# A change to a kernel

A Trainium2 kernel in raw Bass. Each change is traced through the code before it is run; then its result is given, and at the end why.

## The inputs

From the reference program:

~~~python
kernel_name = 'mk_early_fusion_d1_tok_img256_r4_ef3f9c'
~~~

The reference program's inputs, by name, type and shape:

~~~text
x: float32 [64, 64, 64, 1]
txt: float32 [64, 32, 64]
L0_tok_p_w: float32 [32, 3]
L0_tok_p_b: float32 [32]
L0_tok_fw: float32 [4, 2, 32, 32, 12, 12, 2]
L0_tok_w1_w: float32 [4, 32, 32]
L0_tok_w1_b: float32 [4, 32]
L0_tok_w2_w: float32 [4, 32, 32]
L0_tok_w2_b: float32 [4, 32]
L0_tok_q1_w: float32 [4, 32]
L0_tok_q1_b: float32 [4]
L0_tok_q2_w: float32 [1, 4]
L0_tok_q2_b: float32 [1]
L0_ffn_Wg: float32 [64, 8]
L0_ffn_bg: float32 [8]
L0_ffn_bias: float32 [8]
L0_ffn_W1: float32 [8, 64, 128]
L0_ffn_b1: float32 [8, 128]
L0_ffn_W2: float32 [8, 128, 64]
L0_ffn_b2: float32 [8, 64]
~~~

## The kernel

This version passes the check below. Parts that the changes do not touch are left out, as marked.

~~~python
from contextlib import ExitStack
import numpy as np
import concourse.bass as bass
from concourse import mybir
ALU = mybir.AluOpType
ACT = mybir.ActivationFunctionType
AX = mybir.AxisListType
F32 = mybir.dt.float32
F16 = mybir.dt.float16
P = 128
B = 64
S = 64
C = 32
L = 4
MODES = 12
KX = 2 * MODES
MID = 4
OCT = 8
NOCT = C // OCT
N = OCT * B
XP = 16
CH = MODES * B
HC = CH // 2
TXT = 32
SEQ = S + TXT
D = 64
NT = 48
E = 8
HID = 128
# ... lines 30 to 72 left out
def paced(eng, first, lo, hi, last, step):
    for k in range(first, lo):
        step(k, k % 2, k // 2)
    with eng.Fori(lo // 2, hi // 2) as i:
        for p in range(2):
            step(i * 2 + p, p, i)
    for k in range(hi, last):
        step(k, k % 2, k // 2)
def paced4(eng, lo, hi, last, step):
    for k in range(lo):
        step(k, k % 4, k // 2)
    with eng.Fori(0, (hi - lo) // 4) as i:
        for n in range(lo, lo + 4):
            step(i * 4 + n, n % 4, i * 2 + n // 2)
    for k in range(hi, last):
        step(k, k % 4, k // 2)
def wait_alone(eng, sem, value, passed):
    eng.wait_ge(sem, value)
    if not isinstance(value, int):
        eng.sem_inc(passed, 1)
def inside(k, lo, hi):
    return not isinstance(k, int) or lo <= k < hi
def operator_stage(nc, A, scratch, tokens_out):
    with ExitStack() as ctx:
        def sb(name, shape, dt=F32):
            return ctx.enter_context(nc.sbuf_tensor(name, shape, dt))
        def sem(name):
            return ctx.enter_context(nc.semaphore(name))
        TT = 5
# ... lines 102 to 143 left out
        ps = ctx.enter_context(nc.psum_tensor("ps", [P, 8, 512], F32))
# ... lines 145 to 149 left out
        def ea(g):
            return tab[:, T_EA + P * g:T_EA + P * (g + 1)]
        def by_octet(ap):
            return ap.rearrange("p (c o b) -> p o c b", c=16, o=OCT)
        def octets_of(ap):
            return ap.rearrange("p (o c b) -> p o c b", c=16, o=OCT)
        d1, d2 = tab[:, T_D1:T_D1 + 64], tab[:, T_D2:T_D2 + 64]
        ident, bmask = tab[:, T_ID:T_ID + P], tab[:, T_BM:T_BM + 16]
        scale, unscale = scl[:, 4:5], scl[:, 5:6]
        const_ld, zeroed, x_ld = sem("const_ld"), sem("zeroed"), sem("x_ld")
        sp_passed, pool_passed, pe_passed = sem("sp_passed"), sem("pool_passed"), sem("pe_passed")
# ... lines 161 to 178 left out
        NCONST = 9 + 4 * 3
        z_d, u_d, t_d, r_d = (scratch[n] for n in ("z", "u", "t", "r"))
        def prime(eng, *sems):
            for s in sems:
                eng.sem_inc(s, 1)
        block = ctx.enter_context(nc.Block())
        def layers(eng, octets, spectral, epilogue):
            spectral(0, True)
            with eng.Fori(0, L - 1) as l:
                octets(l, True)
                spectral(l + 1, False)
            octets(L - 1, False)
            epilogue()
        def in_layer(eng, main):
            main(0, True, False)
            with eng.Fori(1, NOCT - 1) as n:
                main(n, True, True)
            main(NOCT - 1, False, True)
        def register(*values):
            return not all(isinstance(v, int) for v in values)
        def new_modes_store(eng, m, j, g, new_modes, passed):
            wait_alone(eng, x_ev[j % 2], m * 3 + j // 2 + 1, passed)
            dst = new_modes[:, :, 64 * (2 * j + g):64 * (2 * j + g) + 64].rearrange("o k b -> k o b")
            eng.dma_start(dst, rr[64 * g:64 * g + 48, j % 2, :].rearrange("p (o b) -> p o b", o=OCT)
                          ).then_inc(r_st[g][j % 2], 16)
        def z_store(eng, l, c, q, h, passed):
            wait_alone(eng, zo_ev, l * MODES + c + 1, passed)
            for ri in range(2):
                row = 64 * h + 32 * ri
                eng.dma_start(z_d[c + (KX * ri + MODES * h), :, :, :].rearrange("y o b -> o y b"),
                              zo[row:row + 32, q, :].rearrange("p (y b) -> p y b", b=B)).then_inc(z_st[h][q], 16)
        A_STEPS = MODES // 2
        T_PARTS = ((0, 8), (8, 12), (12, 16))
        X_STEPS = {14: (0,), 15: (1, 2), 16: (3, 4), 17: (5,)}
        @block.sync
        def _(sp):
            prime(sp, *u_st)
            def const(dst, src):
                sp.dma_start(dst, src).then_inc(const_ld, 16)
            const(tab[:, :], A["table"][:, 0:T_SEL])
            sp.dma_start(xs, A["xt"]).then_inc(x_ld, 16)
# ... lines 220 to 233 left out
            def t_store(m, n, part):
                k0, k1 = T_PARTS[part]
                wait_alone(sp, y_ev, m * XP + k1, sp_passed)
                for g in range(2):
                    for x2 in range(2):
                        row, x0 = 64 * g + 24 * x2, 4 * k0 + 2 * g + x2
                        dst = t_d[bass.ds(n * S + x0, k1 - k0, 4), :, :, :].rearrange("k r y n -> (r y) k n")
                        sp.dma_start(dst, half[row:row + 24, k0:k1, :]).then_inc(t_st[part], 16)
            def tt_load(m, n, j):
                if j == 0:
                    for stored in t_st:
                        wait_alone(sp, stored, m * 64 + 64, sp_passed)
                if j == TT or (j == 0 and (register(m) or m > 0)):
                    wait_alone(sp, x_mm, m * 6 + (1 if j == TT else 0), sp_passed)
                for ri in range(2):
                    sp.dma_start(tt[64 * ri:64 * ri + 64, j % TT, :, :],
                                 t_d[bass.ds(n * S, S), ri, 2 * j:2 * j + 2, :]).then_inc(tt_ld[j % TT], 16)
# ... lines 251 to 260 left out
            def spectral(l, first):
                def w_load(c, q):
                    sp.dma_start(wch[:, q, :], A["fwt"][l, :, c, :]).then_inc(w_ld[q], 16)
                def rs_load(c, q):
                    for h in range(2):
                        for ri in range(2):
                            row, n = 64 * h + 32 * ri, (OCT if first else C)
                            src = r_d[0:n, KX * ri + MODES * h + c, :]
                            sp.dma_start(rs[row:row + n, q, :], src).then_inc(rs_ld[q], 16)
                def load(c, q, i):
                    if isinstance(c, int) and c < 4:
                        rs_load(c, q)
                    elif inside(c, 4, MODES):
                        wait_alone(sp, w2_mm, l * MODES + c - 3, sp_passed)
                        rs_load(c, q)
                        wait_alone(sp, mix_mm, l * MODES + c - 3, sp_passed)
                        w_load(c, q)
                    if inside(c, 4, MODES + 4):
                        z_store(sp, l, c - 4, q, 1, sp_passed)
# ... lines 280 to 284 left out
            def octets(l, forward):
                def u_store(n, bt, src=None):
                    m = l * NOCT + n
                    wait_alone(sp, a_lo, m * MODES + 2 * bt + 2 + 1, sp_passed)
                    sp.dma_start(u_d[bass.ds(n * P, P), :, 2 * bt:2 * bt + 2, :],
                                 u[:, bt % 2, :, :, :] if src is None else src).then_inc(u_st[bt % 2], 16)
                def field_load(n, b, first):
                    m = l * NOCT + n
# ... lines 293 to 297 left out
                    for x2 in range(2):
                        for ri in range(2):
                            row, x0 = 48 * x2 + 24 * ri, n * P + S * ri + 32 * b + x2
                            src = u_d[bass.ds(x0, 16, 2), :, :, :].rearrange("x s y n -> (s y) x n")
                            dst = f16[row:row + 24, 8 * b:8 * b + 8, :, :].rearrange("p k g n -> p (k g) n")
                            sp.dma_start(dst, src).then_inc(ut_ld[b], 16)
                def main(n, more, after):
                    m = l * NOCT + n
# ... lines 306 to 320 left out
                        def r_store(j):
                            new_modes_store(sp, m, j, 1, r_d[bass.ds((n - 1) * OCT, OCT)], sp_passed)
# ... lines 323 to 348 left out
            def epilogue():
                for k0 in (0, XP // 2):
                    sp.wait_ge(h_ev, k0 + XP // 2)
                    for b in range(4):
                        sp.dma_start(tokens_out[k0:k0 + XP // 2, :, b, :].rearrange("k c (a y) -> a (k c) y", y=32),
                                     half[b:b + 29:4, k0:k0 + XP // 2, :].rearrange("p k n -> p (k n)").rearrange(
                                         "p (m y) -> p m y", y=32)).then_inc(h_st, 16)
                sp.wait_ge(h_st, 16 * 8)
            layers(sp, octets, spectral, epilogue)
        @block.gpsimd
        def _(pool):
# ... lines 360 to 371 left out
            def spectral(l, first):
                def step(c, q, i):
                    z_store(pool, l, c, q, 0, pool_passed)
                paced4(pool, 4, 12, MODES, step)
            def octets(l, forward):
                def zt_load(n, stored=()):
                    wait_alone(pool, a_mm, (l * NOCT + n) * MODES + 1, pool_passed)
                    pool.dma_start(zt[48:49, 0, :], A["b1w"][bass.ds(l, 1), bass.ds(n * N, N)]).then_inc(zt_ld, 16)
                    for s in stored:
                        wait_alone(pool, s, l * 96 + 96, pool_passed)
                    src = z_d[:, :, bass.ds(n * OCT, OCT), :].rearrange("k (i g) o b -> g k i (o b)", g=2)
                    for g in range(2):
                        pool.dma_start(zt[64 * g:64 * g + 48, :, :], src[g]).then_inc(zt_ld, 16)
                zt_load(0, z_st[0] + z_st[1])
                with pool.Fori(1, NOCT) as n:
# ... lines 387 to 392 left out
        def forward_x_evac(on, m, j):
            eng = nc.scalar if on == 0 else nc.vector
            if j % 2 == on:
                eng.wait_ge(x_mm, m * 6 + j + 1)
                if register(m) or m > 0 or j >= 2:
                    for g in range(2):
                        eng.wait_ge(r_st[g][on], m * 48 + 16 * (j // 2))
                copy = nc.scalar.copy if on == 0 else nc.vector.tensor_copy
                copy(rr[:, on, :], ps_a[on]).then_inc(x_ev[on], 1)
        @block.scalar
        def _(act):
            prime(act, a_hi)
            def high_half(m, ky, q, to=None, banks=ps_a):
                act.wait_ge(a_mm, m * MODES + ky + 1 + 1)
                if to is None:
                    act.wait_ge(u_st[q // 2], m * 48 + ((ky - q) * 4 + 1))
                    to = u[:, q // 2, :, :, :]
                nc.scalar.activation(to[:, 0, q % 2, :], banks[ky % len(banks)], ACT.Copy, scale=scale).then_inc(a_hi, 1)
            def main(m, ob, forward, more, after):
                def step(k, q, i):
                    p = q % 2
                    if inside(k, 0, XP):
# ... lines 415 to 419 left out
                        for g in range(2):
                            if ob is None:
                                rc = by_octet(r[:, p, g, :])
                                nc.scalar.copy(rc[:, 0], xs[:, bass.ds(k * 2 + g, 1), :].rearrange(
                                    "p x (c b) -> p (x c) b", b=4))
                                nc.scalar.activation(rc[:, 1], rc[:, 3], ACT.Copy,
                                                     scale=tab[:, bass.ds(k * 2 + (T_GX + g), 1)]).then_inc(r_ok[g], 1)
                            else:
                                act.wait_ge(b_mm, (ob * XP + k) * 2 + g + 1 + 1)
                                nc.scalar.activation(by_octet(r[:, p, g, :]), octets_of(ps_b[p][g]), ACT.Relu,
                                                     scale=unscale).then_inc(r_ok[g], 1)
                    if forward and inside(k, 1, XP + 1):
                        act.wait_ge(y_mm, m * XP + k)
                        if isinstance(k, int) and k in (1, 5) and (register(m) or m > 0):
                            for stored in (t_st[0:1] if k == 1 else t_st[1:]):
                                act.wait_ge(stored, m * 64)
                        nc.scalar.copy(octets_of(half[:, k - 1, :]), by_octet(ps_f)).then_inc(y_ev, 1)
                    if more and isinstance(k, int) and k < A_STEPS:
                        for ky in (2 * k, 2 * k + 1):
# ... lines 439 to 449 left out
            def spectral(l, first):
                def step(c, q, i):
                    p = q % 2
                    if inside(c, 1, MODES + 1):
                        act.wait_ge(f_new, (l * MODES + c) * 2)
                        nc.scalar.copy(spec[:, c - 1, :], fst[:, 1 - p, :]).then_inc(f_cp, 1)
                        act.wait_ge(mix_mm, l * MODES + c)
                        if register(l, c) or c >= 3:
                            act.wait_ge(w1_mm, l * MODES + c - 2)
                        nc.scalar.copy(zc[:, 1 - p, :].rearrange("p (a n) -> p a n", a=2), ps_mix).then_inc(zc_ev, 1)
                    if inside(c, 0, MODES):
                        act.wait_ge(w_ld[q], l * 48 + ((c - q) * 4 + 16))
# ... lines 462 to 465 left out
            def octets(l, forward):
                act.wait_ge(scale_ok, l + 1)
                for ky in range(MODES):
                    high_half(l * NOCT, ky, ky % 4, u_first[ky // 2], ps_first)
                in_layer(act, lambda n, more, after:
                         main(l * NOCT + n + 1, l * NOCT + n, forward, more, after and forward))
                if forward:
                    for j in range(6):
                        forward_x_evac(0, l * NOCT + NOCT, j)
            def epilogue():
                act.wait_ge(qb_ok, 1)
                act.wait_ge(q_ad, (1 + L * NOCT) * XP)
                def step(k, p, i):
                    nc.scalar.activation(qacc[:, k, :], qacc[:, k, :], ACT.Relu, bias=qb[:, 0:1]).then_inc(q_act, 1)
                paced(act, 0, 0, XP, XP, step)
            layers(act, octets, spectral, epilogue)
        @block.vector
        def _(dve):
# ... lines 484 to 507 left out
            for i in range(1 + L * NOCT):
                cols = wg[:, 0, 0:OCT] if i == 0 else wg[:, 1 + (i - 1) // NOCT, (i - 1) % NOCT * OCT:(i - 1) % NOCT * OCT + OCT]
                v.tensor_copy(wrep[:, P * i:P * i + P].rearrange("p (a o b) -> p a o b", a=4, b=4),
                              cols[:, None, :, None].broadcast_to([C, 4, OCT, 4]))
            v.tensor_copy(q1rep.rearrange("p (a o b) -> p a o b", a=4, b=4),
                          q1t[:, None, :, None].broadcast_to([C, 4, MID, 4])).then_inc(b_ok, 1)
# ... lines 514 to 524 left out
            def low_half(m, ky, q, to=None, banks=ps_a):
                dve.wait_ge(a_hi, m * MODES + ky + 1 + 1)
                to = u[:, q // 2, :, :, :] if to is None else to
                v.scalar_tensor_tensor(out=to[:, 1, q % 2, :], in0=banks[ky % len(banks)], scalar=scale,
                                       in1=to[:, 0, q % 2, :], op0=ALU.mult, op1=ALU.subtract).then_inc(a_lo, 1)
            def main(m, ob, forward, more, after):
# ... lines 531 to 561 left out
            def scale_of_layer(l):
                done = [0]
                def then(ins):
                    done[0] += 1
                    ins.then_inc(peak_ok, 1)
                    dve.wait_ge(peak_ok, l * 7 + done[0])
# ... lines 568 to 576 left out
                then(v.tensor_scalar(unscale, scl[:, 3:4], 2.0 ** -24, None, ALU.mult))
                then(v.tensor_scalar(scale, scl[:, 6:7], 2.0 ** 14, None, ALU.mult))
                dve.sem_inc(scale_ok, 1)
            def spectral(l, first):
# ... lines 581 to 610 left out
            def octets(l, forward):
                for ky in range(MODES):
                    low_half(l * NOCT, ky, ky % 4, u_first[ky // 2], ps_first)
                in_layer(dve, lambda n, more, after:
                         main(l * NOCT + n + 1, l * NOCT + n, forward, more, after and forward))
                if forward:
                    for j in range(6):
                        forward_x_evac(1, l * NOCT + NOCT, j)
            def epilogue():
                def step(k, p, i):
                    dve.wait_ge(q2_mm, k + 1)
                    v.tensor_scalar(half[0:32, k, :], ps_a[p][0:32, :], q2b[:, 0:1], None, ALU.add).then_inc(h_ev, 1)
                paced(dve, 0, 0, XP, XP, step)
            layers(dve, octets, spectral, epilogue)
        @block.tensor
        def _(pe):
            prime(pe, a_mm, b_mm)
            mm = nc.tensor.matmul
            pe.wait_ge(const_ld, 16 * NCONST)
            pe.wait_ge(b_ok, 7)
# ... lines 631 to 639 left out
            def stage_a(m, ky, banks=ps_a):
                pe.wait_ge(a_lo, m * MODES + max(ky + 1 - len(banks), 0) + 1)
                mm(banks[ky % len(banks)], ea(ky % 2), zt[:, ky // 2, :], start=True, stop=True).then_inc(a_mm, 1)
            def forward_x(m, j, adone):
                if j < 2 and (register(adone) or adone > 0):
                    pe.wait_ge(a_lo, adone * MODES + j)
                pe.wait_ge(tt_ld[j % TT], m * (64 if j % TT == 0 else 32) + 32 * (j // TT) + 32)
                if register(m) or m > 0 or j >= 2:
                    pe.wait_ge(x_ev[j % 2], m * 3 + j // 2)
                for g in range(2):
                    last = mm(ps_a[j % 2][64 * g:64 * g + 64, :], d2, tt[:, j % TT, g, :], start=True, stop=True)
                last.then_inc(x_mm, 1)
# ... lines 652 to 692 left out
            def start_a(m, gdone):
                pe.wait_ge(zt_ld, m * (16 * 3) + 16 * 3)
                for par in range(2):
                    pe.wait_ge(x_ev[par], gdone * 3)
# ... lines 697 to 699 left out
            def spectral(l, first):
# ... lines 701 to 706 left out
                def step(c, q, i):
# ... lines 708 to 715 left out
                    if inside(c, 1, MODES + 1):
# ... lines 717 to 721 left out
                        for ky in range(MODES):
                            for h in range(2):
                                rows = slice(64 * h, 64 * h + 64)
                                last = mm(ps_mix[rows, ky // 6, B * (ky % 6):B * (ky % 6) + B],
                                          wch[rows, (q - 1) % 4, 64 * ky:64 * ky + 64], fst[rows, 1 - p, B * ky:B * ky + B],
# ... lines 727 to 731 left out
                            pe.wait_ge(zo_ev, l * MODES + c - 2)
                        for a in range(2):
                            last = mm(ps_w1[:, a, :], w1s[:, :], zc[:, p, HC * a:HC * a + HC], start=True, stop=True)
                        last.then_inc(w1_mm, 1)
                paced4(pe, 4, 12, 14, step)
                pe.wait_ge(peak_ok, l * 7 + 2)
                nc.tensor.transpose(ps_a[0][0:1, 0:P], scl[:, 0:1], ident).then_inc(row_mm, 1)
                pe.wait_ge(one_ok, l + 1)
                mm(ps_a[1][:, 0:1], ones[:, :], scl[0:1, 1:2], start=True, stop=True).then_inc(all_mm, 1)
            def octets(l, forward):
                pe.wait_ge(f_new, l * (2 * MODES) + 2 * MODES)
                pe.wait_ge(zc_ev, l * MODES + MODES)
                pe.wait_ge(zo_ev, l * MODES + MODES)
                pe.wait_ge(scale_ok, l + 1)
                start_a(l * NOCT, l * NOCT + 1)
                for ky in range(MODES):
                    stage_a(l * NOCT, ky, ps_first)
                in_layer(pe, lambda n, more, after:
                         main(l * NOCT + n + 1, l * NOCT + n, forward, more, after and forward, not after))
                if forward:
                    for j in range(6):
                        forward_x(l * NOCT + NOCT, j, l * NOCT + NOCT)
            def epilogue():
                def step(k, p, i):
                    if not isinstance(k, int) or k >= 2:
                        pe.wait_ge(h_ev, k - 1)
                    pe.wait_ge(q_act, k + 1)
                    mm(ps_a[p][0:32, :], q2m[:, :], qacc[:, k, :], start=True, stop=True).then_inc(q2_mm, 1)
                paced(pe, 0, 2, XP, XP, step)
            layers(pe, octets, spectral, epilogue)
def token_stage(nc, A, h_d, out):
    with ExitStack() as ctx:
        def sb(name, shape, dt=F32):
            return ctx.enter_context(nc.sbuf_tensor(name, shape, dt))
        def sem(name):
            return ctx.enter_context(nc.semaphore(name))
        NG = NT // 4
        HALVES = slice(0, NT // 2), slice(NT // 2, NT)
        NC = NT // 8
        SCALE = 256.0
        WSCALE = 1024.0
        tok = sb("tok", [P, NT, D])
        f = sb("f", [P, NT, D])
        att = sb("att", [P, NT, D])
        tmp = sb("tmp", [P, NT, D])
        z = att
        fhl = sb("fhl", [P, 3, NT, 2, D], F16)
        x = sb("x", [P, 3, NT * P], F16)
        zhl, zx = fhl[:, 0, :, :, :], x[:, 0, :]
        fj = sb("fj", [P, 2, D])
        e = sb("e", [P, 2, 1024])
        ot = sb("ot", [P, 512])
        rs = sb("rsum", [P, NT, NC])
        st = sb("st", [P, 8, NT])
        idt = sb("idt", [P, P])
        idh = sb("idh", [P, P], F16)
        self32 = sb("self32", [P, E * P])
        sel = sb("sel", [P, E * P], F16)
        w1 = sb("w1", [P, E, HID])
        w1h = sb("w1h", [P, 2, E, HID], F16)
        w2 = sb("w2", [P, E, D])
        wgt = sb("wgt", [P, E])
        wgh = sb("wgh", [P, 2, E], F16)
        wscl = sb("wscl", [P, 8])
        ones = sb("ones_tok", [1, P])
        b1 = sb("b1", [P, E])
        b2 = sb("b2", [P, 2, P])
        bgb = sb("bgb", [P, 2, E])
        order = sb("order", [P, E])
        lg = sb("lg", [P, NT, E])
        cw = sb("cw", [P, NT, E])
        pick = sb("pick", [P, 2, NT, E])
        wt32 = sb("wt32", [P, NT * P])
        wth = sb("wth", [P, NT * P], F16)
        wscale, wunscale = wscl[:, 5:6], wscl[:, 6:7]
        hb = e[:, :, :].rearrange("p a (b n) -> p a b n", b=2)
        hw = sb("hw", [P, 2, 2, 512])
        ps = ctx.enter_context(nc.psum_tensor("ps_tok", [P, 8, 512], F32))
        ld, small, chain, rooted = sem("ld"), sem("small"), sem("chain"), sem("rooted")
        sp_passed = sem("sp_passed_tok")
        to_root, root_ok = sem("to_root"), sem("root_ok")
        to_square, square_ok = sem("to_square"), sem("square_ok")
        peak_ok, row_mm, one_ok, all_mm, w1_ok = (sem(n) for n in (
            "wpeak_ok", "wrow_mm", "wone_ok", "wall_mm", "w1_ok"))
        idh_ok, split_ok = sem("idh_ok"), sem("split_ok")
        p_mm, p_ev = sem("p_mm"), [sem("p_ev0"), sem("p_ev1")]
        s_mm, exp_ok, fj_ok, pv_mm = (sem(n) for n in ("s_mm", "exp_ok", "fj_ok", "pv_mm"))
        ot_ok, ot_mm, att_ok = (sem(n) for n in ("ot_ok", "ot_mm", "att_ok"))
        zt_ok = [sem("zt_ok0"), sem("zt_ok1")]
        z_ok, zt_mm, lg_mm, cw_ok, wt_mm, wt_ok = (sem(n) for n in (
            "z_ok", "zt_mm", "lg_mm", "cw_ok", "wt_mm", "wt_ok"))
        h_mm, h_ok, wb_mm, hw_ok, y_mm, y_ok, yt_mm, o_ok, o_st = (sem(n) for n in (
            "th_mm", "th_ok", "wb_mm", "hw_ok", "ty_mm", "ty_ok", "yt_mm", "o_ok", "o_st"))
        N_LD, N_SMALL = 10, 11
        def prime(eng, *sems):
            for s in sems:
                eng.sem_inc(s, 1)
        block = ctx.enter_context(nc.Block())
        @block.sync
        def _(sp):
            tv = A["txt"].rearrange("b s d -> b (s d)")
            tf = tok[:, :, :].rearrange("p t d -> p (t d)")
            for b in range(4):
                sp.dma_start(tf[2 * b:2 * b + 121:8, :].rearrange("p (k n) -> p k n", k=12),
                             h_d[0:12, :, b, :].rearrange("k c n -> c k n")).then_inc(ld, 16)
                sp.dma_start(tf[2 * b + 1:2 * b + 122:8, 0:16 * D].rearrange("p (k n) -> p k n", k=4),
                             h_d[12:16, :, b, :].rearrange("k c n -> c k n")).then_inc(ld, 16)
            sp.dma_start(tf[1:P:2, 16 * D:], tv).then_inc(ld, 16)
            sp.dma_start(idt[:, :], A["table"][:, T_ID:T_ID + P]).then_inc(ld, 16)
            sp.wait_ge(rooted, 1)
            for dst, src in (
                    (self32[:, :], A["table"][:, T_SEL:T_END]),
                    (w1[0:64, :, :], A["ew1"].rearrange("e c h -> c e h")),
                    (w1[64:P, :, :], A["ew1"].rearrange("e c h -> c e h")),
                    (w2[:, :, :], A["ew2"].rearrange("e h c -> h e c")),
                    (wgt[0:64, :], A["wg"]), (wgt[64:P, :], A["wg"]),
                    (b1[:, :], A["eb1"]), (b2[0:E, 0, 0:D], A["eb2"]), (b2[0:E, 1, D:], A["eb2"]),
                    (bgb[:, 0, :], A["bg"]), (bgb[:, 1, :], A["bias"])):
                sp.dma_start(dst, src).then_inc(small, 16)
            ov = out.rearrange("b (r t) d -> (b r) (t d)", r=2)
            with sp.Fori(0, NC) as q:
                wait_alone(sp, o_ok, q + 1 + 1, sp_passed)
                sp.dma_start(ov[:, bass.ds(q * 8 * D, 8 * D)], tok[:, bass.ds(q * 8, 8), :].rearrange("p t d -> p (t d)")
                             ).then_inc(o_st, 16)
            sp.wait_ge(o_st, 16 * NC)
        @block.gpsimd
        def _(pool):
            g = nc.gpsimd
            g.memset(b2[:, :, :], 0.0)
            g.memset(wt32[:, :], 0.0)
            g.memset(wth[:, :], 0.0).then_inc(rooted, 1)
        def wide(col, n=D):
            return col[:, :, None].broadcast_to([P, col.shape[1], n])
        @block.vector
        def _(dve):
            prime(dve, ot_ok, att_ok, hw_ok, y_ok, o_ok)
            v = nc.vector
            done = [0]
            def then(ins):
                done[0] += 1
                ins.then_inc(chain, 1)
                dve.wait_ge(chain, done[0])
            n_root = [0]
            def root(ins):
                n_root[0] += 1
                ins.then_inc(to_root, 1)
            def center(src, dst, T):
                then(v.tensor_reduce(st[:, 0, T], src[:, T, :], AX.X, ALU.add))
                then(v.tensor_scalar(st[:, 0, T], st[:, 0, T], 1.0 / D, None, ALU.mult))
                v.tensor_tensor(dst[:, T, :], src[:, T, :], wide(st[:, 0, T]), ALU.subtract).then_inc(to_square, 1)
            n_square = [0]
            def squares(T):
                n_square[0] += 1
                dve.wait_ge(square_ok, n_square[0])
                return v.tensor_reduce(st[:, 1, T], tmp[:, T, :], AX.X, ALU.add)
            def variance(T):
                then(squares(T))
                root(v.tensor_scalar(st[:, 2, T], st[:, 1, T], 1.0 / D, 1e-5, ALU.mult, ALU.add))
            dve.wait_ge(ld, 16 * N_LD)
            v.tensor_copy(idh[:, :], idt[:, :]).then_inc(idh_ok, 1)
            for T in HALVES:
                center(tok, f, T)
            for T in HALVES:
                variance(T)
            for half, T in enumerate(HALVES):
                dve.wait_ge(root_ok, half + 1)
                then(v.reciprocal(st[:, 3, T], st[:, 2, T]))
                then(v.tensor_tensor(st[:, 4, T], st[:, 1, T], st[:, 3, T], ALU.mult))
                then(v.tensor_scalar(st[:, 4, T], st[:, 4, T], 1e-12, None, ALU.max))
# ... lines 901 to 911 left out
            for i in range(E):
                v.memset(order[:, i:i + 1], float(E - i))
            with dve.Fori(NG // 4, NG // 2) as i:
                dve.wait_ge(p_mm, i * 2 + 2)
                v.tensor_copy(x[:, :, bass.ds(i * 1024 + 512, 512)], ps[:, 3:6, :]).then_inc(p_ev[1], 1)
# ... lines 917 to 924 left out
                v.tensor_reduce(wscl[0:1, 3:4], ps[0:1, 7, 0:P], AX.X, ALU.max).then_inc(one_ok, 1)
                dve.wait_ge(all_mm, 1)
                then(v.tensor_scalar(wscl[:, 1:2], ps[:, 7, P:P + 1], 2.0 ** -60, None, ALU.max))
                then(v.tensor_scalar(wscl[:, 2:3].bitcast(mybir.dt.int32), wscl[:, 1:2].bitcast(mybir.dt.int32),
                                     0x7F800000, None, ALU.bitwise_and))
                then(v.reciprocal(wscl[:, 4:5], wscl[:, 2:3]))
                then(v.tensor_scalar(wunscale, wscl[:, 2:3], 2.0 ** -14 / SCALE, None, ALU.mult))
                then(v.tensor_scalar(wscale, wscl[:, 4:5], 2.0 ** 14, None, ALU.mult))
                for w, wh in ((w1[:, :, :], w1h), (wgt[:, :], wgh)):
                    then(v.tensor_scalar(wh[:, 0], w, wscale, None, ALU.mult))
                    v.scalar_tensor_tensor(out=wh[:, 1], in0=w, scalar=wscale, in1=wh[:, 0],
                                           op0=ALU.mult, op1=ALU.subtract).then_inc(w1_ok, 1)
            scale_of_weights()
            with dve.Fori(0, NC) as ci:
                def step(j, p, i):
                    if not (isinstance(j, int) and j < 2):
                        dve.wait_ge(pv_mm, ci * NT + j - 1)
                    else:
                        dve.wait_ge(att_ok, ci + 1)
                    v.tensor_copy(fj[:, p, :], f[:, bass.ds(j, 1), :].rearrange("p t d -> p (t d)")
                                  ).then_inc(fj_ok, 1)
                paced(dve, 0, 2, NT, NT, step)
                dve.wait_ge(pv_mm, ci * NT + NT)
                v.tensor_copy(ot[:, :], ps[:, 4, :]).then_inc(ot_ok, 1)
                dve.wait_ge(ot_mm, ci + 1)
                v.tensor_copy(att[:, bass.ds(ci * 8, 8), :].rearrange("p (h s) d -> p s h d", h=2),
                              ps[:, 5, :].rearrange("p (s h d) -> p s h d", s=4, h=2)).then_inc(att_ok, 1)
            dve.wait_ge(exp_ok, NC * NT + 1)
            dve.wait_ge(att_ok, NC + 1)
            then(v.tensor_reduce(st[:, 4, :], rs[:, :, :], AX.X, ALU.add))
            then(v.reciprocal(st[:, 5, :], st[:, 4, :]))
            then(v.tensor_scalar(st[:, 5, :], st[:, 5, :], 1.0 - 0.8, None, ALU.mult))
            for T in HALVES:
                then(v.tensor_tensor(att[:, T, :], att[:, T, :], wide(st[:, 5, T]), ALU.mult))
                v.scalar_tensor_tensor(out=att[:, T, :], in0=f[:, T, :], scalar=0.8, in1=att[:, T, :],
                                       op0=ALU.mult, op1=ALU.add).then_inc(to_square, 1)
            for T in HALVES:
                root(squares(T))
            for half, T in enumerate(HALVES):
                dve.wait_ge(root_ok, 2 + half + 1)
                then(v.tensor_scalar(st[:, 4, T], st[:, 1, T], 1e-12, None, ALU.max))
                then(v.reciprocal(st[:, 5, T], st[:, 4, T]))
                then(v.tensor_tensor(att[:, T, :], att[:, T, :], wide(st[:, 5, T]), ALU.mult))
                then(v.tensor_tensor(tok[:, T, :], tok[:, T, :], att[:, T, :], ALU.add))
                center(tok, z, T)
            for T in HALVES:
                variance(T)
            for half, T in enumerate(HALVES):
                dve.wait_ge(root_ok, 4 + half + 1)
                then(v.reciprocal(st[:, 3, T], st[:, 2, T]))
                then(v.tensor_tensor(z[:, T, :], z[:, T, :], wide(st[:, 3, T]), ALU.mult))
                then(v.tensor_scalar(zhl[:, T, 0, :], z[:, T, :], SCALE, None, ALU.mult))
                v.scalar_tensor_tensor(out=zhl[:, T, 1, :], in0=z[:, T, :], scalar=SCALE, in1=zhl[:, T, 0, :],
                                       op0=ALU.mult, op1=ALU.subtract).then_inc(z_ok, 1)
            for i in range(NG // 2 + 1, NG, 2):
                dve.wait_ge(zt_mm, i + 1)
                v.tensor_copy(zx[:, 512 * i:512 * i + 512], ps[:, i % 2, :]).then_inc(zt_ok[1], 1)
            then(v.tensor_tensor(bgb[:, 0, :], bgb[:, 0, :], bgb[:, 1, :], ALU.add))
            dve.wait_ge(lg_mm, 1)
            then(v.scalar_tensor_tensor(out=lg[:, :, :], in0=ps[:, 2, 0:NT * E].rearrange("p (t e) -> p t e", e=E),
                                        scalar=wunscale, in1=bgb[:, 0:1, :].broadcast_to([P, NT, E]),
                                        op0=ALU.mult, op1=ALU.add))
            for n in range(2):
                top = st[:, 4 + n, :]
                then(v.tensor_reduce(top, lg[:, :, :], AX.X, ALU.max))
                then(v.tensor_tensor(pick[:, n, :, :], lg[:, :, :], wide(top, E), ALU.is_equal))
                then(v.tensor_tensor(pick[:, n, :, :], pick[:, n, :, :], order[:, None, :].broadcast_to([P, NT, E]),
                                     ALU.mult))
                then(v.tensor_reduce(st[:, 6, :], pick[:, n, :, :], AX.X, ALU.max))
                then(v.tensor_tensor(pick[:, n, :, :], pick[:, n, :, :], wide(st[:, 6, :], E), ALU.is_equal))
                if n == 0:
                    then(v.scalar_tensor_tensor(out=lg[:, :, :], in0=pick[:, 0, :, :], scalar=-3e38,
                                                in1=lg[:, :, :], op0=ALU.mult, op1=ALU.add))
            root(v.tensor_tensor(st[:, 6, :], st[:, 5, :], st[:, 4, :], ALU.subtract))
            dve.wait_ge(root_ok, n_root[0])
            then(v.tensor_scalar(st[:, 0, :], st[:, 6, :], 1.0, None, ALU.add))
            then(v.reciprocal(st[:, 1, :], st[:, 0, :]))
            then(v.tensor_tensor(st[:, 2, :], st[:, 1, :], st[:, 6, :], ALU.mult))
            then(v.tensor_tensor(cw[:, :, :], pick[:, 0, :, :], wide(st[:, 1, :], E), ALU.mult))
            then(v.tensor_tensor(lg[:, :, :], pick[:, 1, :, :], wide(st[:, 2, :], E), ALU.mult))
            v.tensor_tensor(cw[:, :, :], cw[:, :, :], lg[:, :, :], ALU.add).then_inc(cw_ok, 1)
            v.tensor_copy(sel[:, :], self32[:, :]).then_inc(cw_ok, 1)
            dve.wait_ge(rooted, 1)
            for i in range(NG):
                dve.wait_ge(wt_mm, i + 1)
                cols = slice(512 * i, 512 * i + 512)
                src = ps[0:E, 3 + i % 2, :]
                v.tensor_copy(wt32[0:E, cols], src)
                then(v.tensor_scalar(wth[0:E, cols], src, WSCALE, None, ALU.mult))
                v.scalar_tensor_tensor(out=wth[32:32 + E, cols], in0=src, scalar=WSCALE, in1=wth[0:E, cols],
                                       op0=ALU.mult, op1=ALU.subtract).then_inc(wt_ok, 1)
            with dve.Fori(0, NC) as q:
                for i in range(E):
                    for par in range(2):
                        dve.wait_ge(wb_mm, q * (2 * E) + (2 * i + par + 1))
                        dve.wait_ge(h_ok, q * (2 * E) + (2 * i + par + 1) + 1)
                        if i >= 2:
                            dve.wait_ge(y_mm, q * E + (i - 1))
                        v.tensor_tensor(hw[:, i % 2, par, :], ps[:, 4 + par, :], hb[:, i % 2, par, :], ALU.mult
                                        ).then_inc(hw_ok, 1)
                dve.wait_ge(y_mm, q * E + E)
                v.tensor_copy(ot[:, :], ps[:, 6, :]).then_inc(y_ok, 1)
                dve.wait_ge(yt_mm, q + 1)
                chunk = tok[:, bass.ds(q * 8, 8), :].rearrange("p (h s) d -> p s h d", h=2)
                v.tensor_tensor(chunk, ps[:, 7, :].rearrange("p (s h d) -> p s h d", s=4, h=2), chunk, ALU.add
                                ).then_inc(o_ok, 1)
        @block.scalar
        def _(act):
            prime(act, exp_ok, h_ok, *p_ev)
            def root(n, cols, T):
                act.wait_ge(to_root, n)
                nc.scalar.activation(st[:, cols, T], st[:, cols, T], ACT.Sqrt).then_inc(root_ok, 1)
            def square(n, src, T):
                act.wait_ge(to_square, n)
                nc.scalar.activation(tmp[:, T, :], src[:, T, :], ACT.Square).then_inc(square_ok, 1)
            for half, T in enumerate(HALVES):
                square(half + 1, f, T)
            for half, T in enumerate(HALVES):
                root(half + 1, slice(1, 3), T)
            with act.Fori(0, NG // 4) as i:
                for p in range(2):
                    act.wait_ge(p_mm, i * 2 + p + 1)
                    nc.scalar.copy(x[:, :, bass.ds(i * 1024 + 512 * p, 512)], ps[:, 3 * p:3 * p + 3, :]).then_inc(p_ev[p], 1)
            with act.Fori(NG // 4, NG // 2) as i:
                act.wait_ge(p_mm, i * 2 + 1)
                nc.scalar.copy(x[:, :, bass.ds(i * 1024, 512)], ps[:, 0:3, :]).then_inc(p_ev[0], 1)
            with act.Fori(0, NC) as ci:
                def step(j, p, i):
                    act.wait_ge(s_mm, ci * NT + j + 1)
                    if not (isinstance(j, int) and j < 2):
                        act.wait_ge(pv_mm, ci * NT + j - 1)
                    else:
                        act.wait_ge(ot_ok, ci + 1)
                    nc.scalar.activation(e[:, p, :], ps[:, 2 * p:2 * p + 2, :].rearrange("p a n -> p (a n)"), ACT.Exp,
                                         scale=1.0 / (SCALE * SCALE),
                                         accum_out=rs[:, bass.ds(j, 1), bass.ds(ci, 1)].rearrange("p t c -> p (t c)")
                                         ).then_inc(exp_ok, 1)
                paced(act, 0, 2, NT, NT, step)
            for src, cols, before in ((att, slice(1, 2), 2), (z, slice(1, 3), 4)):
                for half, T in enumerate(HALVES):
                    square(before + half + 1, src, T)
                for half, T in enumerate(HALVES):
                    root(before + half + 1, cols, T)
            for i in [*range(NG // 2), *range(NG // 2, NG, 2)]:
                act.wait_ge(zt_mm, i + 1)
                nc.scalar.copy(zx[:, 512 * i:512 * i + 512], ps[:, i % 2, :]).then_inc(zt_ok[0], 1)
            act.wait_ge(to_root, 7)
            nc.scalar.activation(st[:, 6, :], st[:, 6, :], ACT.Exp).then_inc(root_ok, 1)
            act.wait_ge(small, 16 * N_SMALL)
            act.wait_ge(w1_ok, 2)
            with act.Fori(0, NC) as q:
                for i in range(E):
                    for par in range(2):
                        act.wait_ge(h_mm, q * (2 * E) + (2 * i + par + 1))
                        if i >= 2:
                            act.wait_ge(hw_ok, q * (2 * E) + (2 * i + par - 3) + 1)
                        else:
                            act.wait_ge(hw_ok, q * (2 * E) + 1)
                        nc.scalar.activation(hb[:, i % 2, par, :], ps[:, 2 * (i % 2) + par, :], ACT.Relu,
                                             bias=b1[:, i:i + 1], scale=wunscale).then_inc(h_ok, 1)
        @block.tensor
        def _(pe):
            mm = nc.tensor.matmul
            pe.wait_ge(idh_ok, 1)
            def transposes(i):
                for p in range(2):
                    pe.wait_ge(p_ev[p], i + 1)
                    for kind in range(3):
                        for t in range(4):
                            src = fhl[:, kind, bass.ds(i * 8 + (4 * p + t), 1), :, :].rearrange("p t c d -> p (t c d)")
                            last = mm(ps[:, 3 * p + kind, P * t:P * t + P], src, idh[:, :], start=True, stop=True)
                    last.then_inc(p_mm, 1)
            for half in range(2):
                pe.wait_ge(split_ok, half + 1)
                with pe.Fori(NG // 4 * half, NG // 4 * (half + 1)) as i:
                    transposes(i)
            for p in range(2):
                pe.wait_ge(p_ev[p], NG // 2 + 1)
            pe.wait_ge(peak_ok, 1)
            nc.tensor.transpose(ps[0:1, 7, 0:P], wscl[:, 0:1], idt[:, :]).then_inc(row_mm, 1)
            pe.wait_ge(one_ok, 1)
            mm(ps[:, 7, P:P + 1], ones[:, :], wscl[0:1, 3:4], start=True, stop=True).then_inc(all_mm, 1)
            with pe.Fori(0, NC) as ci:
                def step(j, p, i):
                    if inside(j, 0, NT):
                        if not (isinstance(j, int) and j < 2):
                            pe.wait_ge(exp_ok, ci * NT + j - 1 + 1)
                        else:
                            pe.wait_ge(exp_ok, ci * NT + 1)
                        for h in range(2):
                            for kind in range(2):
                                last = mm(ps[:, 2 * p + h, :], x[:, 1 + kind, bass.ds(j * P, P)],
                                          x[:, 0, bass.ds(ci * 1024 + 512 * h, 512)], start=(kind == 0), stop=(kind == 1))
                        last.then_inc(s_mm, 1)
                    if inside(j, 1, NT + 1):
                        pe.wait_ge(exp_ok, ci * NT + j + 1)
                        pe.wait_ge(fj_ok, ci * NT + j)
                        if isinstance(j, int) and j == 1:
                            pe.wait_ge(ot_ok, ci + 1)
                        q = 1 - p
                        for h in range(2):
                            last = mm(ps[64 * h:64 * h + 64, 4, :], fj[:, q, :], e[:, q, 512 * h:512 * h + 512],
                                      start=isinstance(j, int) and j == 1, stop=isinstance(j, int) and j == NT)
                        last.then_inc(pv_mm, 1)
                paced(pe, 0, 2, NT, NT + 1, step)
                pe.wait_ge(ot_ok, ci + 1 + 1)
                pe.wait_ge(att_ok, ci + 1)
                for s in range(4):
                    last = nc.tensor.transpose(ps[:, 5, P * s:P * s + P], ot[:, P * s:P * s + P], idt[:, :])
                last.then_inc(ot_mm, 1)
            for i in range(NG):
                pe.wait_ge(z_ok, i // (NG // 2) + 1)
                if i >= 2:
                    late = max(i - 2 - NG // 2, 0)
                    if late % 2:
                        pe.wait_ge(zt_ok[1], late // 2 + 1)
                    else:
                        pe.wait_ge(zt_ok[0], i - 1 - late + late // 2)
                for s in range(4):
                    src = zhl[:, 4 * i + s, :, :].rearrange("p c d -> p (c d)")
                    last = mm(ps[:, i % 2, P * s:P * s + P], src, idh[:, :], start=True, stop=True)
                last.then_inc(zt_mm, 1)
            pe.wait_ge(w1_ok, 2)
            pe.wait_ge(zt_ok[0], NG // 2 + NG // 4)
            pe.wait_ge(zt_ok[1], NG // 4)
            for t in range(NT):
                for c in range(2):
                    last = mm(ps[:, 2, E * t:E * t + E], zx[:, P * t:P * t + P], wgh[:, c, :],
                              start=(c == 0), stop=(c == 1))
            last.then_inc(lg_mm, 1)
            pe.wait_ge(cw_ok, 2)
            for i in range(NG):
                if i >= 2:
                    pe.wait_ge(wt_ok, i - 1)
                for s in range(4):
                    last = nc.tensor.transpose(ps[0:E, 3 + i % 2, P * s:P * s + P], cw[:, 4 * i + s, :], idt[:, :])
                last.then_inc(wt_mm, 1)
            pe.wait_ge(wt_ok, NG)
            with pe.Fori(0, NC) as q:
                def down(i):
                    for par in range(2):
                        pe.wait_ge(hw_ok, q * (2 * E) + (2 * i + par + 1) + 1)
                        last = mm(ps[64 * par:64 * par + 64, 6, :], w2[:, i, :], hw[:, i % 2, par, :],
                                  start=False, stop=(i == E - 1))
                    last.then_inc(y_mm, 1)
                for i in range(E):
                    for par in range(2):
                        if i >= 2:
                            pe.wait_ge(h_ok, q * (2 * E) + (2 * i + par - 3) + 1)
                        else:
                            pe.wait_ge(h_ok, q * (2 * E) + 1)
                        for c in range(2):
                            last = mm(ps[:, 2 * (i % 2) + par, :], w1h[:, c, i, :],
                                      zx[:, bass.ds(q * 1024 + 512 * par, 512)], start=(c == 0), stop=(c == 1))
                        last.then_inc(h_mm, 1)
                    for par in range(2):
                        if i >= 1:
                            pe.wait_ge(hw_ok, q * (2 * E) + (2 * i + par - 1) + 1)
                        else:
                            pe.wait_ge(hw_ok, q * (2 * E) + 1)
                        mm(ps[:, 4 + par, :], sel[:, P * i:P * i + P], wth[:, bass.ds(q * 1024 + 512 * par, 512)],
                           start=True, stop=True).then_inc(wb_mm, 1)
                    if i == 0:
                        pe.wait_ge(y_ok, q + 1)
                        for par in range(2):
                            mm(ps[:, 6, :], b2[:, par, :], wt32[:, bass.ds(q * 1024 + 512 * par, 512)],
                               start=(par == 0), stop=False)
                    else:
                        down(i - 1)
                down(E - 1)
                pe.wait_ge(y_ok, q + 1 + 1)
                pe.wait_ge(o_ok, q + 1)
                for s in range(4):
                    last = nc.tensor.transpose(ps[:, 7, P * s:P * s + P], ot[:, P * s:P * s + P], idt[:, :])
                last.then_inc(yt_mm, 1)
def build_kernel(nc, A, out):
    scratch = {
        "z": nc.dram_tensor("modes_scratch", [2 * KX, MODES, C, B], F32).ap(),
        "r": nc.dram_tensor("new_modes_scratch", [C, 2 * KX, CH], F32).ap(),
        "u": nc.dram_tensor("inverse_scratch", [NOCT * P, 2, MODES, N], F16).ap(),
        "t": nc.dram_tensor("forward_scratch", [NOCT * S, 2, MODES, N], F32).ap(),
    }
    h_d = nc.dram_tensor("h_scratch", [XP, 16, 4, 4 * S], F32).ap()
    operator_stage(nc, A, scratch, h_d)
    token_stage(nc, A, h_d, out)
def kernel(**inputs):
    import concourse.bacc as _bacc
    from concourse.bass_utils import run_bass_kernel_spmd as _run
    def get(name):
        return np.asarray(inputs[name])
    def tok(name):
        return get("L0_tok_" + name)
    pw, pb, fw = tok("p_w"), tok("p_b"), tok("fw")
    by_mode = fw.transpose(0, 1, 2, 4, 5, 6, 3)
    arrays = {
        "table": constant_table(),
        "xt": get("x")[..., 0].transpose(1, 2, 0).reshape(32, P, B).transpose(1, 0, 2),
        "w1t": tok("w1_w").transpose(0, 2, 1),
        "w2t": tok("w2_w").transpose(0, 2, 1),
        "w2": tok("w2_w"),
        "pt": np.concatenate([pw.T, pb[None]], 0),
        "pc": np.pad(np.concatenate([pw, pb[:, None]], 1), ((0, 0), (0, OCT - MID))),
        "q1t": tok("q1_w").T,
        "b2t": tok("w2_b").T,
        "b1t": tok("w1_b").T,
        "q1b": np.tile(np.repeat(tok("q1_b"), 4), 8)[:, None],
        "q2c": np.tile(np.repeat(tok("q2_w")[0], 4), 8)[:, None],
        "q2b": np.broadcast_to(tok("q2_b"), (32, 1)),
        "b1w": np.repeat(tok("w1_b"), B, axis=1),
        "fwt": np.stack([by_mode, by_mode[:, :, :, :, :, ::-1]], 2).reshape(L, P, MODES, CH),
        "txt": get("txt"),
        "ew1": get("L0_ffn_W1"),
        "ew2": get("L0_ffn_W2"),
        "wg": get("L0_ffn_Wg"),
        "eb1": get("L0_ffn_b1").T,
        "eb2": get("L0_ffn_b2"),
        "bg": np.broadcast_to(get("L0_ffn_bg"), (P, E)),
        "bias": np.broadcast_to(get("L0_ffn_bias"), (P, E)),
    }
    arrays = {f"in_{name}": np.ascontiguousarray(a) for name, a in arrays.items()}
    nc = _bacc.Bacc("TRN2", target_bir_lowering=False, num_devices=1)
    A = {name[3:]: nc.dram_tensor(name, a.shape, mybir.dt.from_np(a.dtype), kind="ExternalInput").ap()
         for name, a in arrays.items()}
    out = nc.dram_tensor("out_dram", (B, SEQ, D), F32, kind="ExternalOutput").ap()
# ... lines 1249 to 1252 left out
~~~

## The check

Each version is built for the chip and then run in the instruction-level simulator with its race detector on. The run must end, and the outputs must be finite and agree with the reference within bounds. A version can fail by a data race, a semaphore race, a deadlock, NaN or inf, wrong values, a read of memory that it has not written, or a refusal by the build. The simulator fills memory that was never written with NaN and refuses most reads of bytes that still belong to an earlier tile. The race detector takes semaphore waits and drains, with what follows from them, as order. Queue order serves between TensorE's matmuls and transposes, except in the row-tile case below; on another engine it does not order a compute instruction's write after an earlier compute instruction's read, whatever the distance. It also counts as data races, when nothing orders them, two engines on one PSUM bank and 32-partition quadrant, reads included; two matmuls from different row tiles of one tiling mode into one bank and quadrant; and two Pool instructions in which different Q7 cores both read or both write the same 16 partitions, the cores being counted from each operand's start partition. A wait on an engine's compute instruction covers its earlier compute instructions. Most reads of SBUF or PSUM bytes last written under another tensor's name are refused, padding included.

## Change 1, to the kernel above

~~~diff
--- before.py
+++ after.py
@@ -813,6 +813,7 @@
         to_square, square_ok = sem("to_square"), sem("square_ok")
         peak_ok, row_mm, one_ok, all_mm, w1_ok = (sem(n) for n in (
             "wpeak_ok", "wrow_mm", "wone_ok", "wall_mm", "w1_ok"))
+        wt_hi = sem("wt_hi")
         idh_ok, split_ok = sem("idh_ok"), sem("split_ok")
         p_mm, p_ev = sem("p_mm"), [sem("p_ev0"), sem("p_ev1")]
         s_mm, exp_ok, fj_ok, pv_mm = (sem(n) for n in ("s_mm", "exp_ok", "fj_ok", "pv_mm"))
@@ -1006,11 +1007,12 @@
             v.tensor_copy(sel[:, :], self32[:, :]).then_inc(cw_ok, 1)
             dve.wait_ge(rooted, 1)
             for i in range(NG):
-                dve.wait_ge(wt_mm, i + 1)
                 cols = slice(512 * i, 512 * i + 512)
-                src = ps[0:E, 3 + i % 2, :]
-                v.tensor_copy(wt32[0:E, cols], src)
-                then(v.tensor_scalar(wth[0:E, cols], src, WSCALE, None, ALU.mult))
+                src = ps[0:E, 3 + i % 4, :]
+                if i % 2:
+                    dve.wait_ge(wt_mm, i + 1)
+                    v.tensor_copy(wt32[0:E, cols], src)
+                dve.wait_ge(wt_hi, i + 1)
                 v.scalar_tensor_tensor(out=wth[32:32 + E, cols], in0=src, scalar=WSCALE, in1=wth[0:E, cols],
                                        op0=ALU.mult, op1=ALU.subtract).then_inc(wt_ok, 1)
             with dve.Fori(0, NC) as q:
@@ -1070,6 +1072,13 @@
                 nc.scalar.copy(zx[:, 512 * i:512 * i + 512], ps[:, i % 2, :]).then_inc(zt_ok[0], 1)
             act.wait_ge(to_root, 7)
             nc.scalar.activation(st[:, 6, :], st[:, 6, :], ACT.Exp).then_inc(root_ok, 1)
+            act.wait_ge(rooted, 1)
+            for i in range(NG):
+                cols = slice(512 * i, 512 * i + 512)
+                act.wait_ge(wt_mm, i + 1)
+                if i % 2 == 0:
+                    nc.scalar.copy(wt32[0:E, cols], ps[0:E, 3 + i % 4, :])
+                nc.scalar.activation(wth[0:E, cols], ps[0:E, 3 + i % 4, :], ACT.Copy, scale=WSCALE).then_inc(wt_hi, 1)
             act.wait_ge(small, 16 * N_SMALL)
             act.wait_ge(w1_ok, 2)
             with act.Fori(0, NC) as q:
@@ -1154,10 +1163,10 @@
             last.then_inc(lg_mm, 1)
             pe.wait_ge(cw_ok, 2)
             for i in range(NG):
-                if i >= 2:
-                    pe.wait_ge(wt_ok, i - 1)
+                if i >= 4:
+                    pe.wait_ge(wt_ok, i - 3)
                 for s in range(4):
-                    last = nc.tensor.transpose(ps[0:E, 3 + i % 2, P * s:P * s + P], cw[:, 4 * i + s, :], idt[:, :])
+                    last = nc.tensor.transpose(ps[0:E, 3 + i % 4, P * s:P * s + P], cw[:, 4 * i + s, :], idt[:, :])
                 last.then_inc(wt_mm, 1)
             pe.wait_ge(wt_ok, NG)
             with pe.Fori(0, NC) as q:
~~~

### Trace

1. Hunks.
- Hunk 1: new semaphore `wt_hi`.
- Hunk 2 (VectorE): `src` moves from bank `3 + i % 2` to `3 + i % 4` (banks 3 to 6). The `wt_mm` wait and the copy into `wt32[0:E, cols]` remain for odd `i` only. The `then(tensor_scalar)` into `wth[0:E, cols]` goes, with its `chain` increment and wait. A wait `wt_hi >= i + 1` comes before the `scalar_tensor_tensor`.
- Hunk 3 (ScalarE): a wait on `rooted`, then a loop of `NG` = 12 trips: wait `wt_mm >= i + 1`, for even `i` a copy into `wt32`, then an activation from the bank into `wth[0:E, cols]` that increments `wt_hi`.
- Hunk 4 (TensorE): transposes write bank `3 + i % 4`; the reuse wait becomes `wt_ok >= i - 3` for `i >= 4`.

2. Accesses per trip, all on partitions 0 to 7, so quadrant 0 of the bank.
- i = 0, bank 3: TensorE writes, `wt_mm` = 1. ScalarE waits for 1, copies, activates, `wt_hi` = 1. VectorE waits `wt_hi >= 1`, reads, `wt_ok` = 1.
- i = 1, bank 4: TensorE writes, `wt_mm` = 2. ScalarE waits for 2 and activates from `ps[0:E, 4, :]`, `wt_hi` = 2. VectorE waits `wt_mm >= 2`, copies from `ps[0:E, 4, :]`, then waits `wt_hi >= 2` and reads again.
- i = 6, bank 5: as i = 0, with `wt_mm` = 7 and `wt_hi` = 7.
- i = 11, bank 6: as i = 1, with `wt_mm` = 12 and `wt_hi` = 12.

3. Even trips: can both engines be on the bank together? ScalarE's copy and activation both precede the increment of `wt_hi`, and a wait on an engine's compute instruction covers its earlier compute instructions. VectorE's only read sits behind `dve.wait_ge(wt_hi, i + 1)`. That wait also carries the order from TensorE, since ScalarE passed `act.wait_ge(wt_mm, i + 1)` first. Even trips are ordered.

4. Odd trips: what orders VectorE's `v.tensor_copy(wt32[0:E, cols], src)` against ScalarE's `nc.scalar.activation(wth[0:E, cols], ps[0:E, 3 + i % 4, :], ...)`?
- At i = 1 the copy stands behind `rooted >= 1`, `wt_hi >= 1` (trip 0) and `wt_mm >= 2`. `wt_hi` = 1 covers ScalarE's reads of bank 3 only. `dve.wait_ge(wt_hi, i + 1)` with value 2 comes after the copy.
- The activation stands behind `rooted >= 1` and `wt_mm >= 2`. ScalarE waits on no VectorE semaphore in this loop.
- Does `wt_mm` = 2 imply the copy? TensorE has no `wt_ok` wait for `i < 4`, and the copy itself waits for `wt_mm >= 2`, so it cannot come before that increment.
- At i = 5 (bank 4 again) TensorE waits `wt_ok >= 2`, which covers VectorE's trip 1, not trip 5. At i = 11 it waits `wt_ok >= 8`, trip 7.

So one increment of `wt_mm` releases both reads of the same bank and quadrant, with no wait in either direction. The Trainium skill, "PSUM — Partial Sum Buffer", states that a ScalarE read and a VectorE read on one bank and quadrant collide, and that readers then mostly get wrong data. The check counts this pair as a data race, reads included. It arises at i = 1, 3, 5, 7, 9, 11, first on bank 4.

5. Reuse of banks inside the loop. At i = 4 TensorE overwrites bank 3 after `wt_ok >= 1`. That increment rides on VectorE's last read of trip 0, which followed `wt_hi >= 1`, so ScalarE's reads are covered as well. At i = 11, `wt_ok >= 8` is trip 7, bank 3 + 3 = 6, the same bank. The count matches the ring of four.

6. Banks 5 and 6 are new here: are the earlier users finished? Bank 5 was last read by VectorE's copy into `att` in the attention loop; bank 4 by the copy into `ot`. Both are earlier VectorE instructions than the two that increment `cw_ok`, and `pe.wait_ge(cw_ok, 2)` precedes the transposes. Bank 3 was read by ScalarE's `Exp`, covered by `dve.wait_ge(exp_ok, NC * NT + 1)` before `cw_ok`. Bank 6 has no earlier access in the printed lines of this stage; lines 901 to 911 and 917 to 924 are left out.

7. Later users of banks 3 to 6 and of `wt32`, `wth`. The expert loop writes banks 0 to 7 and reads both buffers behind `pe.wait_ge(wt_ok, NG)`. `wt_ok` = 12 follows `wt_hi >= 12`, which covers all ScalarE reads and its writes of `wt32` and `wth[0:E]`. VectorE's copies of odd trips precede its last `scalar_tensor_tensor`. All twelve column blocks of `wt32[0:E]` are written: six by each engine.

8. SBUF order. The Pool memsets of `wt32` and `wth` end with `then_inc(rooted, 1)`; the new `act.wait_ge(rooted, 1)` puts ScalarE's writes after them. `in1=wth[0:E, cols]` is read after `wt_hi >= i + 1`, the increment of the instruction that writes it. The two engines write different columns of `wt32` and different partitions of `wth` (0 to 7, 32 to 39).

9. Removed waits. The twelve `chain` increments go together with their waits and with the Python counter `done`; no `then` call is printed after this loop. The dropped `wt_mm` wait on even trips was replaced in step 3. `wt_hi` has a single incrementing engine and counts 1 to 12, so each wait has one increment that meets it.

10. Is there a cycle? ScalarE reaches the loop after the `Exp` that increments `root_ok` to 7, which VectorE needs before `cw_ok`. The new loop follows that instruction, so `cw_ok` does not depend on it. The chain is `wt_mm` i + 1, `wt_hi` i + 1, `wt_ok` i + 1, transposes of i + 4, always forward. `small` and `w1_ok` are waited for afterwards. No cycle forms.

11. Legality and values. ScalarE may read PSUM and writes SBUF; the scale is an immediate, 1024.0. The fp16 output goes to SBUF, so the 4-byte write rule of PSUM does not apply. `scalar_tensor_tensor` keeps one PSUM input and one SBUF input. The low half is `src * WSCALE - wth[0:E]`, so high plus low restores the product however ScalarE rounds. One more semaphore is small against the 256 on the core, of which some are reserved.

12. Weighing. Counts, bank reuse, coverage and legality close. One fault remains: on odd trips the VectorE copy and the ScalarE activation read one PSUM bank in quadrant 0 with only the shared `wt_mm` wait before them. The missing order lies in the semaphore structure and does not depend on timing. The forecast is a data race, first at i = 1 on bank 4, before any output is compared.

Verdict before the run: it fails with a data race (chance of passing: 4 in 100).

### Result

The version failed with a data race.

~~~text
PsumBankConflict: PSUM bank conflict (core 0): DVE READ(ps_tok) and the earlier Activation READ(ps_tok) both use PSUM bank 4, partitions 0-31, and nothing orders them: the earlier instruction is Activation instruction #1545 and engine DVE is only synchronized with Activation instructions through #1544.
Prior Instruction I-10257 : ACT Activation wait:S[wt_mm]>=2 out=[dt.float16@wth_set+512:[[6144, 8], [1, 512]]] in=[dt.float32@ps_tok_set+2048:[[4096, 8], [1, 512]], 0, 1024, 0] func=ActivationFunctionType.Copy  update:S[wt_hi]++1
Current Instruction I-9914 : DVE TensorCopy wait:S[wt_mm]>=2 out=[dt.float32@wt32_set+512:[[6144, 8], [1, 512]]] in=[dt.float32@ps_tok_set+2048:[[4096, 8], [1, 512]]] 
~~~

## Trying a fix

Step 4 found it: the message's DVE TensorCopy and ACT Activation both wait only for `wt_mm` >= 2 at i = 1, on bank 4. Activation #1545 increments `wt_hi` to 2; #1544 is as far as VectorE is synchronized. The copy belongs behind the `wt_hi` wait.

~~~diff
--- before.py
+++ after.py
@@ -1010,8 +1010,7 @@
                 cols = slice(512 * i, 512 * i + 512)
                 src = ps[0:E, 3 + i % 4, :]
+                dve.wait_ge(wt_hi, i + 1)
                 if i % 2:
-                    dve.wait_ge(wt_mm, i + 1)
                     v.tensor_copy(wt32[0:E, cols], src)
-                dve.wait_ge(wt_hi, i + 1)
                 v.scalar_tensor_tensor(out=wth[32:32 + E, cols], in0=src, scalar=WSCALE, in1=wth[0:E, cols],
                                        op0=ALU.mult, op1=ALU.subtract).then_inc(wt_ok, 1)
~~~

Both VectorE reads of an odd trip now follow `wt_hi >= i + 1`, hence ScalarE's activation and, through its `wt_mm` wait, the transposes. `wt_ok` still rides on the last VectorE read, so bank reuse stays covered, and no cycle or new count appears. The split of `wt32` and the ring of four banks remain. The residual risk is a fault the first one hid, such as an earlier user of bank 6 in left-out lines. Chance of passing: 94 in 100.

The patched version passed the check.

The run confirms that placing the `wt_hi` wait before the copy removes the conflict, and it showed no further fault; the patched version was not run on a chip. The patch cures the fault by real order. It gives up only VectorE's freedom to copy before ScalarE's activation of an odd trip ends, and keeps the split and the four banks. The forecast's doubt over bank 6 rested on left-out lines, as it said.

## Why change 1 failed

Two engines must not use one PSUM bank and quadrant at once, reads included. The message and the Trainium skill, "PSUM — Partial Sum Buffer", agree on this. Before the change VectorE made all the evacuation reads of this loop, so no second engine read the bank there.

A chip would be harmed when the reads overlap: that page reports a collision error and mostly wrong read data. No chip run is shown.

The trace in hindsight. The forecast of the trace was right, and step 4 decided it.

Step 6 rested partly on left-out lines, for the earlier use of bank 6. Step 11 says too much with "restores the product": the low half is stored in fp16 as well, so high plus low gives the product only up to the rounding of the low half, as before the change. Apart from that, the patched version keeps banks 3 to 6, the wait `wt_ok >= i - 3`, the dropped `chain` increments and the ScalarE loop, and it passes, so the conclusions of steps 5 to 11 on order, values and legality hold for the simulator. The later odd trips (3, 5, 7, 9, 11) are not in the message; their conflict follows from the same lines. The trace named no second fault, and the run showed none.

To carry over. When the evacuation of a PSUM bank is split between ScalarE and VectorE, list every read of that bank and quadrant per trip and check that each cross-engine pair is ordered one way or the other, by a wait of one reader on the other or by a chain of waits that leads from one to the other. A shared wait on the TensorE producer orders neither reader against the other.
